# A change to a kernel

A Trainium2 kernel in raw Bass. Each change is traced through the code before it is run; then its result is given, and at the end why.

## The inputs

From the reference program:

~~~python
kernel_name = 'mk_decoder_postln_d2_seqx_r4_bc47c2'
~~~

The reference program's inputs, by name, type and shape:

~~~text
x: float32 [8, 100, 256]
ctx_1024: float32 [8, 361, 256]
mask_Bx1xSxS2_ik1: int32 [8, 1, 100, 361]
L0_attn_Wa_w: float32 [64, 256]
L0_attn_Wa_b: float32 [64]
L0_attn_B_w: float32 [64, 256]
L0_attn_C_w: float32 [256, 64]
L0_attn_D_w: float32 [256, 256]
L0_xattn_Wq: float32 [256, 256]
L0_xattn_bq: float32 [256]
L0_xattn_Wk: float32 [256, 256]
L0_xattn_bk: float32 [256]
L0_xattn_Wv: float32 [256, 256]
L0_xattn_bv: float32 [256]
L0_xattn_Wo: float32 [256, 256]
L0_xattn_bo: float32 [256]
L0_ffn_gate_w: float32 [8, 256]
L0_ffn_expert_w: float32 [8, 256, 256]
L0_ffn_expert_b: float32 [8, 256]
L0_ffn_combine_w: float32 [256, 256]
L1_attn_norm_w: float32 [4, 256]
L1_attn_W_in: float32 [4, 1024, 256]
L1_attn_conv_w: float32 [4, 512, 4]
L1_attn_conv_b: float32 [4, 512]
L1_attn_W_x: float32 [4, 96, 512]
L1_attn_W_dt: float32 [4, 512, 64]
L1_attn_b_dt: float32 [4, 512]
L1_attn_A_log: float32 [4, 512, 16]
L1_attn_D: float32 [4, 512]
L1_attn_W_out: float32 [4, 256, 512]
L1_xattn_Wq: float32 [256, 256]
L1_xattn_bq: float32 [256]
L1_xattn_Wk: float32 [256, 256]
L1_xattn_bk: float32 [256]
L1_xattn_Wv: float32 [256, 256]
L1_xattn_bv: float32 [256]
L1_xattn_Wo: float32 [256, 256]
L1_xattn_bo: float32 [256]
L1_ffn_clip_x: float32 [1]
L1_ffn_clip_down: float32 [1]
L1_ffn_w_gate: float32 [704, 256]
L1_ffn_w_up: float32 [704, 256]
L1_ffn_w_down: float32 [256, 704]
~~~

## The kernel

This version passes the check below. Parts that the changes do not touch are left out, as marked.

~~~python
from contextlib import ExitStack
import concourse.bass as bass
from concourse import mybir
ALU = mybir.AluOpType
ACT = mybir.ActivationFunctionType
F32 = mybir.dt.float32
BF16 = mybir.dt.bfloat16
I32 = mybir.dt.int32
AX = mybir.AxisListType
RMAX = bass.bass_isa.ReduceOp.max
B, S, D = 8, 100, 256
SK = 361
T = B * S
# ... lines 14 to 16 left out
H, DK = 16, 16
KC = 3
# ... lines 19 to 23 left out
RK, NS, DC = 64, 16, 4
G = 2
GB = B // G
GT = GB * S
I = 704
IC = 8
IP = I // IC
QMAX = 127.0
# ... lines 32 to 35 left out
ROUND = 12582912.0
# ... lines 37 to 42 left out
QUAD = 4
QUADS = H // QUAD
# ... lines 45 to 150 left out
        self.eng, self.sem, self.n = eng, sem, 0
# ... lines 152 to 186 left out
        self.zt = region.take(2, D)
# ... lines 188 to 194 left out
def decoder(nc, inp, out):
    ctx = ExitStack()
    with ctx:
        def sem(name):
            return ctx.enter_context(nc.semaphore(name))
# ... lines 200 to 203 left out
        x_tok = sb("x_tok", [S, B, D])
# ... lines 205 to 215 left out
        stat8 = stat[:, :, :].rearrange("p a (h c) -> p (a h) c", h=2)
# ... lines 217 to 289 left out
        xT5 = ffn.take(KD, T)
        xqT = ffn.take(KD, T, dtype=BF16)
# ... lines 292 to 294 left out
        hh = ffn.take(IC, T)
        hq = ffn.take(IC, T, dtype=BF16)
        sil = ffn.take(DEEP, GT)
        sdb = ffn.take(D)
        fo = ffn.take(4, D)
# ... lines 300 to 303 left out
        ld_attn, ld_moe, ld_ffn = (sem(n) for n in ("ld_attn", "ld_moe", "ld_ffn"))
# ... lines 305 to 308 left out
        n_stat, n_step, n_root = sem("n_stat"), sem("n_step"), sem("n_root")
# ... lines 310 to 319 left out
        PEAKS_AT = (H + 3, 2 * H + 11, 4 * H + 3)
# ... lines 321 to 329 left out
        def ended(g, name):
            yield from (b for b in fin(g, AT[name][0]) if b < B - 1)
            yield from (b for b in fin(g, AT[name][1]) if b == B - 1)
        def keys_at(g, layer):
            for c in range(KD):
# ... lines 335 to 338 left out
                for b in pre(g, AT["1K"][c]):
                    if b > 0:
                        yield b, c
        def values_at(g, layer):
            for kc in range(KC):
                if layer == 1:
                    for b in pre(g, AT["1V"][kc]):
                        yield b, kc
                    continue
                for b in pre(g, AT["V0"][kc]):
                    if b == 0:
                        yield b, kc
                for b in pre(g, AT["V"][kc]):
                    if b > 0:
                        yield b, kc
        def quad_steps(n):
            return range(QUAD * n, QUAD * n + QUAD)
        def has_head(v):
            return 0 <= v < B * H
        def has_quad(n):
            return 0 <= n < B * QUADS
        class Attn:
            def __init__(self, layer, rows):
# ... lines 362 to 371 left out
                self.zt = rows.zt
# ... lines 373 to 389 left out
                self.x_ready, self.y_ready = sem(n + "x_ready"), sem(n + "y_ready")
# ... lines 391 to 393 left out
                self.so_free = sem(n + "so_free")
                self.mask_ready = sem(n + "mask_ready")
                self.out_ready = sem(n + "out_ready")
                self.place = {k: n for n, k in enumerate(self.order())}
# ... lines 398 to 403 stand in the diff
                            for b, kc in values_at(g, 1):
                                yield b, f"V{kc}"
                            for b in pre(g, AT["1XT"]):
                                yield b, "XT"
                            for b in pre(g, AT["1Q"]):
                                yield from ((b, "Q0"), (b, "Q1"))
                            for b in ended(g, "1O"):
                                yield b, "O"
                            for b in ended(g, "1FT"):
# ... lines 413 to 419 stand in the diff
                for g in self.steps:
                    n, i = divmod(g - QUAD, QUAD)
                    if i and has_quad(n):
                        yield n // QUADS, f"T{n % QUADS}{i - 1}"
                    for b, c in keys_at(g, self.layer):
                        yield b, f"K{c}"
                    for b, kc in values_at(g, self.layer):
                        yield b, f"V{kc}"
                    for b in pre(g, AT["Q"]):
                        yield from ((b, "Q0"), (b, "Q1"))
                    if g == AHEAD["pT"]:
                        yield from ((0, "mT0"), (0, "mT1"))
                    for e in range(2 * CD):
                        if g == AHEAD["pX"][e]:
                            yield 0, f"mX{e}"
                    if g == AHEAD["pB"]:
                        yield 0, "mDB"
                    for c in range(CD):
                        if g == AHEAD["pD"][c]:
                            yield 0, f"mD{c}"
                    for name in ("SM", "O", "XT", "LG"):
                        for b in fin(g, AT[name]):
                            yield b, name
                    for j in range(E // 2):
                        for b in fin(g, AT["E"][j]):
                            yield b, f"E{j}"
                    for name in ("MT", "CM"):
                        for b in fin(g, AT[name]):
                            yield b, name
# ... lines 449 to 478 left out
        attn = [Attn(0, front_rows), Attn(1, back_rows)]
# ... lines 480 to 505 left out
        def step(ins):
            vstep.mark(ins)
            vstep.settle()
# ... lines 509 to 511 left out
        norms = Norms()
        def norm_start(par, z, whole=True, table=stat):
            V = nc.vector
            st = table[0:S, par]
# ... lines 516 to 523 left out
        def norm_root(pool, par, many=1, table=stat):
            G_ = nc.gpsimd
            st = table[0:S, par:par + many]
# ... lines 527 to 538 left out
            G_.tensor_tensor(y, y, t, ALU.mult).then_inc(n_root, 1)
        def norm_end(dve, par, z, dst, done, again=False):
            norms.ended += not again
            st = stat[0:S, par]
            dve.wait_ge(n_root, norms.ended)
            nc.vector.tensor_scalar(dst, z, st[:, 6:7], st[:, 9:10], ALU.subtract, ALU.mult).then_inc(done, 1)
        def norm_end_pool(pool, par, z, dst, done):
            pool.wait_ge(n_root, norms.rooted)
            st = stat[0:S, par]
            nc.gpsimd.tensor_scalar(dst, z, st[:, 6:7], st[:, 9:10], ALU.subtract, ALU.mult).then_inc(done, 1)
# ... lines 549 to 588 left out
        def pe_scores(pe, a, n):
# ... lines 590 to 599 left out
            wait(pe, a.exp_ready if a.layer == 0 else a.max_ready, n * QUAD)
# ... lines 601 to 604 left out
        def pe_probs(pe, a, n, r):
            b, qd = divmod(n, QUADS)
            name = f"T{qd}{r}"
            a.wait_free(pe, b, name)
            for k in range(QUAD):
                i, kc = divmod(r * QUAD + k, KC)
                if k == 0 or kc == 0:
                    if a.layer == 0:
                        pe.wait_ge(a.prob_ready[i // 2], 2 * n + i % 2 + 1)
                    else:
                        pe.wait_ge(a.exp_ready, n * QUAD + i + 1)
                last = nc.tensor.transpose(ps[:, a.bank(b, name), k * S:(k + 1) * S],
                                           a.es[0:S, (n * QUAD + i) % 8, kc * P:(kc + 1) * P], ident[0:S, 0:S])
            last.then_inc(a.prod_full, 1)
        def pe_values(pe, a, n):
            b, qd = divmod(n, QUADS)
            for r in range(KC):
                a.wait_read(pe, b, f"T{qd}{r}")
# ... lines 623 to 682 left out
        def pe_attn(pe, a, steps):
            for g in steps:
                n, i = divmod(g, QUAD)
                if i == 0:
                    if has_quad(n):
                        pe_scores(pe, a, n)
                    if has_quad(n - 2):
                        pe_values(pe, a, n - 2)
                elif has_quad(n - 1):
                    pe_probs(pe, a, n - 1, i - 1)
# ... lines 693 to 696 left out
                if a.layer == 0:
# ... lines 698 to 713 left out
                    for b in fin(g, AT["XT"]):
                        pe.wait_ge(a.x_ready, b + 1)
# ... lines 716 to 724 left out
                    for b in fin(g, AT["CM"]):
                        pe_combine(pe, a, b, b % 2)
        def pe_attn_last(pe, a):
            for n in LAST_QUADS:
                if has_quad(n):
# ... lines 730 to 735 stand in the diff
                    for b, c in keys_at(g, 1):
                        pe_k(pe, a, b, b % 2, c)
                    for b, kc in values_at(g, 1):
                        pe_v(pe, a, b, b % 2, kc)
                    for b in pre(g, AT["1XT"]):
# ... lines 741 to 745 left out
                    for b in ended(g, "1O"):
                        pe_o(pe, a, b, b % 2)
                    if g == H * B + 6:
                        pe_ffn_weights(pe)
                    for b in ended(g, "1FT"):
                        pe.wait_ge(a.x_ready, b + 1)
# ... lines 752 to 758 stand in the diff
            if YBEHIND[b] is not None:
                pe.wait_ge(z1_ready, YBEHIND[b] + 1)
            for k in range(KD):
                mm(ps[0:S, YBANK[b], 0:D], xT0[:, k, b * S:(b + 1) * S], dw_[:, k, :], k == 0, False)
        def pe_xt(pe, b):
# ... lines 764 to 766 left out
            elif b == 0:
                pe.wait_ge(h_ready, G)
                pe.wait_ge(consts, N_CONST)
            for k in range(KD):
                last = nc.tensor.transpose(ps[:, 2 + b % 2, k * S:(k + 1) * S], x_tok[:, b, k * P:(k + 1) * P],
                                           ident[0:S, 0:S])
            last.then_inc(xt_full, 1)
        def act_k(act, a, b, par, c):
            n = f"K{c}"
            a.wait_full(act, b, n)
            if c == 0:
                wait(act, a.s_full, (b - 1) * QUADS)
            nc.scalar.activation(a.kT[:, par, c], ps[:, a.bank(b, n), 0:SK], ACT.Identity,
                                 bias=bk[:, c:c + 1], scale=1.0).then_inc(a.freed(b, n), 1)
        def act_exp(act, a, v):
            n, i = divmod(v, QUAD)
            act.wait_ge(a.max_ready, 2 * n + i // 2 + 1)
            nc.scalar.activation(a.es[0:S, v % 8, 0:SK], ps[0:S, i, 0:SK], ACT.Exp,
                                 bias=hstat[0:S, n % 2, 0, i:i + 1], scale=1.0,
                                 accum_out=hstat[0:S, n % 2, 1, i:i + 1]).then_inc(a.exp_ready, 1)
        def sum_at(n, i):
            c, e = divmod(n % QUADS, 2)
            k = 8 * c + 2 * i + 1 - e
            return slice(k, k + 1)
        def act_exp_last(act, a, v):
            n, i = divmod(v, QUAD)
            act.wait_ge(a.max_ready, v + 1)
            e = a.es[0:S, v % 8, 0:SK]
            nc.scalar.activation(e, e, ACT.Exp, bias=hstat[0:S, n % 2, 0, i:i + 1], scale=-1.0,
                                 accum_out=rsum[0:S, n // QUADS % 2, sum_at(n, i)]).then_inc(a.exp_ready, 1)
        def act_probs(act, a, n, r):
            b, qd = divmod(n, QUADS)
            name = f"T{qd}{r}"
            a.wait_full(act, b, name)
            wait(act, a.av_full, n - 1)
            nc.scalar.activation(a.aT[:, n % 2, r * QUAD * S:(r + 1) * QUAD * S], ps[:, a.bank(b, name), 0:QUAD * S],
                                 ACT.Copy).then_inc(a.freed(b, name), 1)
        def act_turn(act, a, b, name, dst, scale=1.0):
            a.wait_full(act, b, name)
            nc.scalar.activation(dst, ps[:, a.bank(b, name), 0:KD * S], ACT.Copy, scale=scale).then_inc(a.freed(b, name), 1)
        def act_attn(act, a, steps):
            for g in steps:
                n, i = divmod(g, QUAD)
                for b in fin(g, AT["C"]):
                    act.wait_ge(a.av_full, (b + 1) * QUADS)
                    w = QUADS // a.share * S
# ... lines 813 to 815 left out
                if i and has_quad(n - 1):
                    act_probs(act, a, n - 1, i - 1)
                for b, c in keys_at(g, a.layer):
                    act_k(act, a, b, b % 2, c)
                if a.layer == 0:
# ... lines 821 to 849 left out
                    for b in fin(g, AT["LG"]):
                        st = stat[0:S, b % 2]
                        act.wait_ge(a.lg_ready, b + 1)
                        nc.scalar.activation(probs[0:S, b % 2], ps[0:S, a.bank(b, "LG"), 0:E], ACT.Exp,
                                             bias=st[:, 12:13], scale=1.0,
                                             accum_out=st[:, 13:14]).then_inc(a.freed(b, "LG"), 1)
                    for j in range(E // 2):
                        for b in fin(g, AT["E"][j]):
                            a.wait_full(act, b, f"E{j}")
                            wait(act, a.so_free, b * 4 + j - 1)
                            nc.scalar.activation(so[0:S, j % 2], ps[0:S, a.bank(b, f"E{j}"), :], ACT.Tanh,
                                                 scale=0.5).then_inc(a.th_ready, 1)
                    if g == AHEAD["aU"]:
                        am_unit(act, 0)
                    for b in fin(g, AT["MT"]):
                        act_turn(act, a, b, "MT", mxT[:, b % 2], 0.5)
        def act_attn_last(act, a):
            for n in LAST_QUADS:
# ... lines 868 to 873 stand in the diff
                            am_keep(act, ROUNDS - 1, 1, h)
                    for b, c in keys_at(g, 1):
                        act_k(act, a, b, b % 2, c)
                    for b in pre(g, AT["1XT"]):
                        act_turn(act, a, b, "XT", a.x2T[:, b % 2])
                    if g == H * B + 8:
                        act_ffn_weights(act)
                    for b in ended(g, "1FT"):
                        a.wait_full(act, b, "FT")
                        nc.scalar.activation(xT5[:, :, b * S:(b + 1) * S],
                                             ps[:, a.bank(b, "FT"), 0:KD * S].rearrange("p (k t) -> p k t", k=KD),
# ... lines 885 to 896 stand in the diff
            act.wait_ge(xt_full, b + 1)
            nc.scalar.activation(qT_in[:, :, b * S:(b + 1) * S],
                                 ps[:, 2 + b % 2, 0:KD * S].rearrange("p (k t) -> p k t", k=KD),
                                 ACT.Copy).then_inc(xt_ready, 1)
        def gp_residual(pool, a, b):
            pool.wait_ge(a.in_ready, b + 1)
            nc.gpsimd.tensor_tensor(x_tok[:, b, :], a.x1[0:S, b % 2], bob[:, :], ALU.add).then_inc(xo2, 1)
        def pool_attn(pool, a):
            for g in a.steps:
                n, i = divmod(g, QUAD)
                if a.layer == 0:
                    for b in pre(g, AT["xo"]):
                        pool.wait_ge(xt_full, b + 1)
                        nc.gpsimd.tensor_tensor(x_tok[:, b, :], x_tok[:, b, :], bob[:, :], ALU.add).then_inc(xo_ready, 1)
# ... lines 911 to 916 left out
                    if g == AHEAD["gD"]:
                        pool.wait_ge(a.x_ready, B)
# ... lines 919 to 926 left out
                else:
                    for b in pre(g, AT["1x"]):
                        norm_root(pool, b % 2)
                        norm_end_pool(pool, b % 2, a.x1[0:S, b % 2], a.x1[0:S, b % 2], a.in_ready)
                    for b in pre(g, AT["1xe"]):
# ... lines 932 to 938 stand in the diff
            G_ = nc.gpsimd
            def cast(k, n):
                G_.tensor_scalar(exp3[:, k], exb, 1.0, 1.0, ALU.mult, ALU.mult).then_inc(a_bias, 1)
                pool.wait_ge(a_bias, n)
            def left(k, n):
                G_.tensor_tensor(exb, exb, exp3[:, k], ALU.subtract).then_inc(a_bias, 1)
# ... lines 945 to 952 left out
        def pool_front(pool):
# ... lines 954 to 957 left out
            pool_attn(pool, attn[0])
# ... lines 959 to 961 left out
        def dve_v(dve, a, b, par, kc):
            n = f"V{kc}"
            r = rows(kc)
            a.wait_full(dve, b, n)
            if kc == 0:
                wait(dve, a.av_full, (b - 1) * QUADS)
# ... lines 968 to 972 left out
            nc.vector.tensor_tensor(v, ps[0:r, a.bank(b, n), 0:D].rearrange("p (h d) -> p h d", h=per),
                                    bvb[0:r, :].rearrange("p (h d) -> p h d", h=per), ALU.add).then_inc(a.freed(b, n), 1)
        def dve_q(dve, a, b, par):
            for c in range(KD):
                n = f"Q{c}"
                a.wait_full(dve, b, n)
                nc.vector.scalar_tensor_tensor(
                    a.qm[:, par, 2 * c:2 * c + 2],
                    ps[:, a.bank(b, n), 0:S].rearrange("p (o t) -> p o t", o=1).to_broadcast([P, 2, S]), bq[:, c:c + 1],
                    head_rows[:, :].rearrange("p (h o) -> p h o", o=1).to_broadcast([P, 2, S]), ALU.add,
                    ALU.mult).then_inc(a.freed(b, n), 1)
        def dve_scale(dve, a, n, i, k):
            dve.wait_ge(a.exp_ready, n * QUAD + i + k)
            st = hstat[0:S, n % 2]
            step(nc.vector.reciprocal(st[:, 2, i:i + k], st[:, 1, i:i + k]))
            for j in range(i, i + k):
                e = a.es[0:S, (n * QUAD + j) % 8, 0:SK]
                nc.vector.tensor_scalar(e, e, st[:, 2, j:j + 1], CLIP_EPS, ALU.mult,
                                        ALU.max).then_inc(a.prob_ready[j // 2], 1)
        def dve_masked(dve, a, n):
            b = n // QUADS
            if n % QUADS == 0:
                dve.wait_ge(a.mask_ready, b + 1)
            dve.wait_ge(a.s_full, n + 1)
            for i in range(QUAD):
# ... lines 998 to 1006 left out
        def dve_context(dve, a, b):
            dve.wait_ge(a.av_full, (b + 1) * QUADS)
# ... lines 1009 to 1031 left out
        def dve_gates(dve, a, b, par):
            st = stat[0:S, par]
# ... lines 1034 to 1044 left out
            nc.vector.scalar_tensor_tensor(pr, st[:, 16:24], float(TOP), pr, ALU.is_lt, ALU.mult).then_inc(gates_ready, 1)
            dve.wait_ge(gates_ready, b + 1)
        def dve_mix(dve, a, b, par, j):
            m, pr = mx[0:S, par], probs[0:S, par]
            dve.wait_ge(a.th_ready, b * 4 + j + 1)
            nc.vector.scalar_tensor_tensor(so[0:S, j % 2], so[0:S, j % 2], 1.0, ps[0:S, a.bank(b, f"E{j}"), :],
                                           ALU.add, ALU.mult).then_inc(a.freed(b, f"E{j}"), 1)
            a.wait_read(dve, b, f"E{j}")
            for e in (2 * j, 2 * j + 1):
# ... lines 1054 to 1057 left out
                ins = nc.vector.scalar_tensor_tensor(m, src, pr[:, e:e + 1], m, ALU.mult, ALU.add)
# ... lines 1059 to 1063 left out
        def dve_resid(dve, a, b):
# ... lines 1065 to 1067 left out
            nc.vector.tensor_tensor(z, ps[0:S, a.bank(b, "O"), 0:D], x_tok[:, b, :],
                                    ALU.add).then_inc(a.freed(b, "O"), 1)
            a.wait_read(dve, b, "O")
            if a.layer == 1:
                dve.wait_ge(a.in_ready, min(b + 3, B))
                wait(dve, a.x_ready, b - 1)
            norm_start(b % 2, z)
        def query_rows(dve, a, b):
# ... lines 1076 to 1082 left out
            wait(dve, a.x_ready, b - 3)
            norm_start(b % 2, t)
        def dve_attn(dve, a, steps):
            V = nc.vector
            for g in steps:
                if a.layer == 0:
                    dve_quad(dve, a, g)
                elif g % QUAD == 0 and has_quad(g // QUAD):
                    dve_masked(dve, a, g // QUAD)
# ... lines 1092 to 1100 left out
                if a.layer == 0:
# ... lines 1102 to 1110 left out
                    for b in fin(g, AT["N1e"]):
                        norm_end(dve, b % 2, a.zt[0:S, b % 2], a.x2[0:S, b % 2], a.x_ready)
                    for b in fin(g, AT["LG"]):
                        a.wait_full(dve, b, "LG")
                        V.tensor_reduce(stat[0:S, b % 2, 12:13], ps[0:S, a.bank(b, "LG"), 0:E], AX.X, ALU.max,
                                        negate=True).then_inc(a.lg_ready, 1)
                    for b in fin(g, AT["G"]):
# ... lines 1118 to 1121 left out
                    for b in fin(g, AT["N2"]):
                        z = a.zt[0:S, b % 2]
                        a.wait_full(dve, b, "CM")
                        V.tensor_tensor(z, ps[0:S, a.bank(b, "CM"), 0:D], a.x2[0:S, b % 2],
                                        ALU.add).then_inc(a.freed(b, "CM"), 1)
# ... lines 1127 to 1133 left out
                    for b in fin(g, AT["N2e"]):
                        norm_end(dve, b % 2, a.zt[0:S, b % 2], x_tok[:, b, :], a.y_ready)
                        dve.wait_ge(a.y_ready, b + 1)
                        V.tensor_copy(xm[:, b, :], x_tok[:, b, :]).then_inc(a.out_ready, 1)
                else:
                    for b in pre(g, AT["1x"]):
                        query_rows(dve, a, b)
# ... lines 1141 to 1152 stand in the diff
                        V.tensor_scalar(dgs[:, 1], ident[:, :], sd[:, 1:2], None, ALU.mult).then_inc(f_diag, 1)
                    for b in ended(g, "1A"):
                        dve.wait_ge(a.x_ready, b + 1)
                        V.tensor_reduce(axm[0:S, b:b + 1], x_tok[:, b, :], AX.X, ALU.max,
                                        apply_absolute_value=True).then_inc(a.out_ready, 1)
# ... lines 1158 to 1171 left out
        ROUNDS = G * NL
# ... lines 1173 to 1185 left out
        def p_bank(m, n):
            return attn[0].bank(0, "m" + n) if first(m, n) else 6 + place[m, n] % 2
        def p_full(eng, m, n):
            if first(m, n):
                attn[0].wait_full(eng, 0, "m" + n)
            else:
                eng.wait_ge(m_full, place[m, n] + 1)
        def p_free(eng, m, n):
            if first(m, n):
                attn[0].wait_free(eng, 0, "m" + n)
            else:
                wait(eng, m_free[place[m, n] % 2], place[m, n] // 2)
        def p_read(eng, m, n):
            if first(m, n):
                attn[0].wait_read(eng, 0, "m" + n)
            else:
                eng.wait_ge(m_free[place[m, n] % 2], place[m, n] // 2 + 1)
        def p_made(m, n):
            return attn[0].prod_full if first(m, n) else m_full
        def p_done(m, n):
            return attn[0].freed(0, "m" + n) if first(m, n) else m_free[place[m, n] % 2]
# ... lines 1207 to 1256 left out
        def mam_sync(sp):
# ... lines 1258 to 1260 left out
            attn[0].wait_full(sp, B - 1, "O")
            sp_rows_in(sp, 0, 0)
            sp.wait_ge(attn[0].out_ready, B)
# ... lines 1264 to 1276 left out
        def pm_turn(pe, m):
            pe.wait_ge(m_h, m + 1)
            for k in range(KD):
# ... lines 1280 to 1283 left out
                last.then_inc(p_made(m, f"T{k}"), 1)
        def pm_in(pe, m, e):
            if e == (2 if m else 0):
                pe.wait_ge(ld_w, 80 * (m // G + 1))
# ... lines 1288 to 1294 left out
        def pm_conv(pe, m, c):
            pe.wait_ge(m_taps, m // G + 1)
# ... lines 1297 to 1317 left out
        def pm_reduce(pe, unit):
# ... lines 1319 to 1326 left out
            if nq == NQ - 1:
                pe.wait_ge(m_skip, m // G + 1)
                last = mm(ps[:, 4 + c % 2, 0:GT], dgd[:, c], xc[m % G][:, c], False, True)
            last.then_inc(m_red, 1)
        def pm_out(pe, m, h):
            pe.wait_ge(ld_wo, 16 * (m // G + 1))
# ... lines 1333 to 1364 left out
        def guest_pool(pool, u):
            a = attn[1]
            if u == LAST["gZ"]:
# ... lines 1368 to 1370 left out
                nc.gpsimd.tensor_tensor(a.x1[0:S, 0], x_tok[:, 0, :], xm[:, 0, :], ALU.add).then_inc(guest_in, 1)
            if u == LAST["gX"]:
                norm_root(pool, 0)
                pool.wait_ge(n_root, norms.rooted)
                st = stat[0:S, 0]
# ... lines 1376 to 1429 left out
        def am_square_first(act):
            act.wait_ge(attn[0].out_ready, GB)
# ... lines 1432 to 1438 left out
        def am_tap(act, c):
            p_read(act, 0, f"X{c}")
            nc.scalar.activation(xc[0][:, c], dx[:, c], ACT.Identity, bias=cvb[:, c:c + 1],
                                 scale=cvw[:, DC * c + DC - 1:DC * c + DC]).then_inc(m_acc, 1)
        def am_raw_step(act, c):
            n = f"D{c}"
            p_full(act, 0, n)
            nc.scalar.activation(delta[0][:, c], ps[:, p_bank(0, n), 0:GT], ACT.Identity, bias=bdt[:, c:c + 1],
                                 scale=1.0).then_inc(p_done(0, n), 1)
# ... lines 1448 to 1451 left out
        def am_square(act, m, g):
            if m < 2:
                act.wait_ge(attn[0].out_ready, B)
# ... lines 1455 to 1462 left out
            nc.scalar.activation(msq[0:S, 8:12], msq[0:S, 4:8], ACT.Exp, scale=-0.5).then_inc(m_rs, 1)
# ... lines 1464 to 1478 left out
        def am_turned(act, m):
            act.wait_ge(ld_w, 80 * (m // G + 1))
            for k in range(KD):
                n = f"T{k}"
                p_full(act, m, n)
                nc.scalar.activation(hT[:, k], ps[:, p_bank(m, n), 0:GT], ACT.Identity,
                                     scale=nw[:, k:k + 1]).then_inc(p_done(m, n), 1)
        def am_conv(act, m, g, c):
            n = f"X{c}"
            p_full(act, m, n)
            nc.scalar.activation(xc[g][:, c], ps[:, p_bank(m, n), 0:GT], ACT.Identity, bias=cvb[:, c:c + 1],
                                 scale=cvw[:, DC * c + DC - 1:DC * c + DC]).then_inc(m_acc, 1)
# ... lines 1491 to 1494 left out
        def am_conv_out(act, m, g, c):
            n = f"Y{c}"
            p_full(act, m, n)
            nc.scalar.activation(xc[g][:, c], ps[:, p_bank(m, n), 0:GT], ACT.Identity, bias=cvb[:, c:c + 1],
                                 scale=1.0).then_inc(p_done(m, n), 1)
        def am_taps(act, m, l, c):
# ... lines 1501 to 1503 left out
            for k in range(DC):
                last = nc.scalar.activation(taps[:, c - 2, k], ident[:, :], ACT.Identity,
                                            scale=cvw[:, DC * c + k:DC * c + k + 1])
# ... lines 1507 to 1530 left out
        def am_soft(act, m, g, c):
            n = f"D{c}"
            p_full(act, m, n)
            nc.scalar.activation(delta[g][:, c], ps[:, p_bank(m, n), 0:GT], ACT.Softplus, bias=bdt[:, c:c + 1],
                                 scale=1.0).then_inc(p_done(m, n), 1)
        def am_rates(act, l):
            act.wait_ge(ld_w, 80 * (l + 1))
            nc.scalar.activation(aneg[:, l % 2], alog, ACT.Exp).then_inc(m_alog, 1)
# ... lines 1539 to 1621 left out
        def gm_rstd(pool, m):
# ... lines 1623 to 1625 left out
            nc.gpsimd.tensor_scalar(t, s[:, 0:4], 1.0 / D, LN_EPS, ALU.mult, ALU.add).then_inc(m_rstd, 1)
# ... lines 1627 to 1630 left out
            nc.gpsimd.tensor_scalar(tmp, tmp, -0.5, 1.5, ALU.mult, ALU.add).then_inc(m_rstd, 1)
            pool.wait_ge(m_rstd, 5 * m + 4)
            nc.gpsimd.tensor_tensor(nrm4[0:S, :], r0, tmp, ALU.mult).then_inc(m_rstd, 1)
        def gm_root_first(pool):
# ... lines 1635 to 1638 left out
            nc.gpsimd.tensor_scalar(t, s[:, 0:4], 1.0 / D, LN_EPS, ALU.mult, ALU.add).then_inc(m_root, 1)
# ... lines 1640 to 1646 left out
            nc.gpsimd.tensor_scalar(tmp, tmp, -0.5, 1.5, ALU.mult, ALU.add).then_inc(m_root, 1)
# ... lines 1648 to 1652 left out
        def gm_delta(pool, m, g, c):
# ... lines 1654 to 1660 left out
            nc.gpsimd.memset(delta[g][:, c].rearrange("p (b t) -> p b t", b=GB)[:, :, 0:1], RESET).then_inc(m_first, 1)
# ... lines 1662 to 1678 left out
        def mam_pool(pool):
            pool.wait_ge(attn[0].out_ready, B)
# ... lines 1681 to 1702 left out
        def vm_conv(dve, m, g, c0):
            dve.wait_ge(m_acc, 2 * m + CD)
            for s in range(1, DC):
                for c in (c0, c0 + 1):
# ... lines 1707 to 1710 left out
                    ins = nc.vector.scalar_tensor_tensor(a3, x3, cvw[:, k:k + 1], a3, ALU.mult, ALU.add)
# ... lines 1712 to 1717 left out
        def vm_conv_first(dve, c0):
            dve.wait_ge(m_acc, c0 + 2)
            for s in range(1, DC):
                for c in (c0, c0 + 1):
# ... lines 1722 to 1724 left out
                    ins = nc.vector.scalar_tensor_tensor(a3, x3, cvw[:, k:k + 1], a3, ALU.mult, ALU.add)
# ... lines 1726 to 1731 left out
        def vm_first(dve):
            attn[0].wait_read(dve, B - 1, "E3")
            dve.wait_ge(m_bx, 1)
        def vm_half(dve, unit, h):
            nq = unit % NQ
            k = 2 * unit + h
            w = slice(h * 2 * GT, (h + 1) * 2 * GT)
# ... lines 1739 to 1741 left out
            if on_dve(unit):
                nc.vector.tensor_tensor_scan(a, a, bx[:, unit % BX, w], 0.0, ALU.mult, ALU.add).then_inc(m_scan, 1)
# ... lines 1744 to 1746 left out
            else:
                nc.vector.tensor_tensor_scan(y, a, bx[:, unit % BX, w], 0.0, ALU.mult, ALU.add).then_inc(m_scan, 1)
# ... lines 1749 to 1753 left out
        def vm_y(dve, m, c):
            l, g = divmod(m, G)
# ... lines 1756 to 1761 left out
        def mam_dve(dve):
            dve.wait_ge(attn[0].out_ready, B)
            for m in range(ROUNDS):
                g = m % G
# ... lines 1766 to 1781 left out
        axm = sb("axm", [P, B])
        xo2 = sem("xo2")
        def attn1_sync(sp):
            a = attn[1]
            sp.wait_ge(m_y2, CD * (ROUNDS - 1))
            for b in range(2):
                load_ctx(sp, a, b, b)
            sp.wait_ge(m_y2, CD * ROUNDS)
            for dst, name in ((wg_f[0:IP], "w_gate"), (wu_f[0:IP], "w_up"), (wd_f, "w_down")):
                sp.dma_start(dst, inp[name]).then_inc(ld_ffn, 16)
# ... lines 1792 to 1798 stand in the diff
        def attn1_pe(pe):
            pe_attn_last(pe, attn[1])
        def attn1_act(act):
            act_attn_last(act, attn[1])
        def attn1_pool(pool):
            a = attn[1]
# ... lines 1805 to 1812 left out
        def attn1_dve(dve):
            a = attn[1]
            dve.wait_ge(m_zero, 2)
            dve_attn(dve, a, a.steps)
        clip = sb("clip", [P, 2])
        f_sig, f_wq, f_wt, f_wtc, f_amax, f_amaxed, f_xq = (sem(n) for n in (
            "f_sig", "f_wq", "f_wt", "f_wtc", "f_amax", "f_amaxed", "f_xq"))
        f_turned, f_top, f_xr, f_sg = (sem(n) for n in ("f_turned", "f_top", "f_xr", "f_sg"))
# ... lines 1821 to 1826 stand in the diff
        sg, su = wsc[0:IP, 0:8], wsc[0:IP, 8:16]
        rg, ru = wsc[0:IP, 16:24], wsc[0:IP, 24:32]
        sd, rd = wsc[:, 32:34], wsc[:, 34:36]
        sx, rx, shx, rhx = (wsc[:, k:k + 1] for k in (36, 37, 38, 39))
        amx_in, amx_out = wsc[:, 40:42], wsc[:, 42:44]
        hmx = wsc[0:IP, 44:60]
        unround, top = wsc[:, 60:61], wsc[0:1, 61:63]
        zpair = (back_rows.zt[0:S], back_rows.x1[0:S], back_rows.x2[0:S])
        def pe_ffn_weights(pe):
            for t, (q, name) in enumerate(((wg_q, 1), (wu_q, 2))):
                pe.wait_ge(f_wq, 2 * name)
                for k in range(KD):
                    o = ps[:, 2 * t + k, :].bitcast(BF16)
                    for c in range(IC):
                        last = nc.tensor.transpose(o[:, c * IP:(c + 1) * IP], q[0:IP, c, k * P:(k + 1) * P],
                                                   identb[0:IP, 0:IP])
                    last.then_inc(f_wt, 1)
            pe.wait_ge(f_wq, 6)
            for half in range(2):
                pe.wait_ge(f_wtc, half + 1)
                o = ps[0:IP, half, :].bitcast(BF16)
                for c in range(4):
                    for k in range(KD):
                        last = nc.tensor.transpose(o[:, c * D + k * P:c * D + (k + 1) * P],
                                                   wd_q[:, k, (4 * half + c) * IP:(4 * half + c + 1) * IP],
                                                   identb[:, :])
                last.then_inc(f_wt, 1)
        def pe_peak(pe, k):
            pe.wait_ge(f_amax, k + 1)
            nc.tensor.transpose(ps[0:1, 7, 0:P], amx_in[:, k:k + 1], ident[:, :]).then_inc(f_turned, 1)
            pe.wait_ge(f_top, k + 1)
            mm(ps[:, 7, P:P + 1], ones_row[:, :], top[:, k:k + 1], True, True).then_inc(f_amaxed, 1)
        def ffn_pe(pe):
            pe.wait_ge(attn[1].out_ready, B)
            attn[1].wait_read(pe, B - 1, "FT")
# ... lines 1862 to 1867 left out
            for n in range(FU):
                g, c = divmod(n, IC)
                if c == 0:
                    pe.wait_ge(f_xq, g + 1)
                wait(pe, f_sil, n - DEEP + 1)
                wait(pe, f_h, n - DEEP + 1)
                for w, bank in ((wgT, n % DEEP), (wuT, DEEP + n % DEEP)):
                    for k in range(KD):
                        last = mm(ps[0:IP, bank, 0:GT], w[:, k, c * IP:(c + 1) * IP],
                                  xqT[:, k, g * GT:(g + 1) * GT], k == 0, k == KD - 1)
                last.then_inc(f_gu, 1)
# ... lines 1879 to 1885 stand in the diff
                    last = mm(ps[0:S, 2 + b % 4, 0:D], hq[0:IP, c, b * S:(b + 1) * S], wdT[0:IP, c, :],
                              c == 0, c == IC - 1)
                last.then_inc(f_down, 1)
        def act_ffn_weights(act):
            for j in range(4):
                act.wait_ge(f_wt, j + 1)
                w = (wgT, wuT)[j // 2]
                nc.scalar.activation(w[:, j % 2], ps[:, j, :].bitcast(BF16)[:, 0:I], ACT.Copy).then_inc(f_wtc, 1)
            for half in range(2):
# ... lines 1895 to 1923 stand in the diff
                st = stat8[0:S, b]
# ... lines 1925 to 1938 stand in the diff
                                        ALU.mult).then_inc(f_mean, 1)
                pool.wait_ge(f_mean, p + 1)
                nc.gpsimd.tensor_scalar(st[:, :, 11:12], st[:, :, 10:11], -1.0, 0.0, ALU.mult,
                                        ALU.add).then_inc(f_shift, 1)
        weights = ((wg_f[0:IP], wg_q[0:IP], sg, rg, IC), (wu_f[0:IP], wu_q[0:IP], su, ru, IC),
                   (wd_f, wd_q, sd, rd, KD))
        def weight_scale(dve, w):
            f, _, scale, inv, _ = weights[w]
            if w == 0:
                dve.wait_ge(ld_ffn, 16 * 4)
            step(nc.vector.tensor_reduce(scale, f, AX.X, ALU.max, apply_absolute_value=True))
            step(nc.vector.tensor_scalar(scale, scale, 1.0 / QMAX, None, ALU.mult))
            nc.vector.reciprocal(inv, scale).then_inc(f_scaled, 1)
        def quantise_piece(pool, k):
            G_ = nc.gpsimd
            w, k = divmod(k, 6)
            half, pass_ = divmod(k, 3)
            f, q, _, inv, n = weights[w]
            h = slice(half * n // 2, (half + 1) * n // 2)
            if pass_ == 0:
                pool.wait_ge(f_scaled, w + 1)
                for c in range(half * n // 2, (half + 1) * n // 2):
                    last = G_.tensor_scalar(f[:, c], f[:, c], inv[:, c:c + 1], ROUND, ALU.mult, ALU.add)
                last.then_inc(f_round, 1)
            elif pass_ == 1:
                pool.wait_ge(f_round, 2 * w + half + 1)
                G_.tensor_scalar(f[:, h], f[:, h], ROUND + QMAX, ROUND - QMAX - 1, ALU.min, ALU.max).then_inc(f_clamp, 1)
            else:
                pool.wait_ge(f_clamp, 2 * w + half + 1)
                G_.tensor_scalar(q[:, h], f[:, h], -ROUND, 1.0, ALU.add, ALU.mult).then_inc(f_wq, 1)
        def dve_peak(dve, k):
            dve.wait_ge(f_turned, k + 1)
# ... lines 1971 to 1977 stand in the diff
        def h_peak(dve, n):
            g, c = divmod(n, IC)
            dve.wait_ge(f_h, n + 1)
            vstep.mark(nc.vector.tensor_reduce(hmx[:, n:n + 1], hh[0:IP, c, g * GT:(g + 1) * GT], AX.X, ALU.max,
# ... lines 1982 to 1989 stand in the diff
            attn[1].wait_read(dve, B - 1, "FT")
            for g in range(G):
                x = xT5[:, :, g * GT:(g + 1) * GT]
                step(V.tensor_scalar(x, x, rx, ROUND, ALU.mult, ALU.add))
                V.tensor_scalar(x, x, ROUND + QMAX, ROUND - QMAX - 1, ALU.min, ALU.max).then_inc(f_xr, 1)
                if g == 0:
                    vstep.mark(V.tensor_scalar(su, su, sx[0:IP], None, ALU.mult))
                    V.tensor_scalar(sg, sg, sx[0:IP], None, ALU.mult).then_inc(f_sg, 1)
            vstep.settle()
            for n in range(FU):
                g, c = divmod(n, IC)
                h = hh[0:IP, c, g * GT:(g + 1) * GT]
                dve.wait_ge(f_sil, n + 1)
                V.scalar_tensor_tensor(h, ps[0:IP, DEEP + n % DEEP, 0:GT], su[:, c:c + 1], sil[0:IP, n % DEEP],
                                       ALU.mult, ALU.mult).then_inc(f_h, 1)
                if n:
                    h_peak(dve, n - 1)
            h_peak(dve, FU - 1)
            vstep.settle()
# ... lines 2009 to 2018 stand in the diff
                k = 2 * (p % 2)
                z = zpair[p % 3]
                dve.wait_ge(f_down, 2 * p + 2)
                wait(dve, f_out, 2 * p - 4)
                V.tensor_tensor(z, ps[0:S, 2 + k:4 + k, 0:D],
                                sdb[0:S, :].rearrange("p (o d) -> p o d", o=1).to_broadcast([S, 2, D]),
                                ALU.mult).then_inc(f_z, 1)
                dve.wait_ge(f_z, p + 1)
# ... lines 2027 to 2032 stand in the diff
            sp.dma_start(xT0[:, :, 0:GT], inp["xT"][:, :, 0:GT]).then_inc(ld_ab, 16)
            sp.dma_start(wa, inp["WaT"]).then_inc(ld_ab, 16)
            sp.dma_start(wb, inp["BwT"]).then_inc(ld_ab, 16)
            sp.dma_start(xT0[:, :, GT:T], inp["xT"][:, :, GT:T]).then_inc(ld_x1, 16)
# ... lines 2037 to 2039 left out
            sp.dma_start(x_tok[:, :, :], inp["x_tok"]).then_inc(ld_tok, 16)
            sp.dma_start(exb, inp["exb"].rearrange("o (p c) -> (o p) c", p=P)).then_inc(ld_exb, 16)
            sp.dma_start(front_rows.ctxT[:, 0], inp["ctxT"][0]).then_inc(attn[0].ctx_in[0], 16)
# ... lines 2043 to 2046 left out
            load_ctx(sp, attn[0], 1, 1)
# ... lines 2048 to 2051 left out
            ctx_rest(sp, attn[0])
# ... lines 2053 to 2055 left out
        def _(pe):
            for g in range(G):
# ... lines 2058 to 2061 left out
                t = slice(g * GT, (g + 1) * GT)
# ... lines 2063 to 2069 left out
            for b in range(B):
                pe.wait_ge(h_ready, b // GB + 1)
# ... lines 2072 to 2076 left out
            a = attn[0]
# ... lines 2078 to 2087 left out
        def _(act):
            a = attn[0]
            act.wait_ge(consts, 5)
            nc.scalar.activation(warm[0:1, 0:1], cst[0:1, 1:2], ACT.Sigmoid)
            act.wait_ge(ld_wab, 16)
            act.wait_ge(consts, N_CONST)
            for g in range(G):
                act.wait_ge(ab_full, g + 1)
                nc.scalar.activation(
                    dec[0:NST, g * GT:(g + 1) * GT].rearrange("p (b t) -> p b t", b=GB)[:, :, 1:S],
                    ps[0:NST, 2 * g, 0:GT].rearrange("p (b t) -> p b t", b=GB)[:, :, 1:S],
                    ACT.Sigmoid, bias=wab[0:NST, 0:1], scale=1.0).then_inc(dec_ready, 1)
# ... lines 2100 to 2145 left out
        def _(dve):
# ... lines 2147 to 2149 left out
            for g in range(G):
                dve.wait_ge(dec_ready, g + 1)
                t = slice(g * GT, (g + 1) * GT)
                nc.vector.tensor_tensor_scan(hst[0:NST, t], dec[0:NST, t], ps[0:NST, 2 * g + 1, 0:GT], 0.0,
                                             ALU.mult, ALU.add).then_inc(h_ready, 1)
            dve.wait_ge(ld_tok, 16)
            for b in range(B):
# ... lines 2157 to 2159 left out
                nc.vector.tensor_tensor(z, ps[0:S, YBANK[b], 0:D], x_tok[:, b, :], ALU.add).then_inc(z1_ready, 1)
# ... lines 2161 to 2230 left out
~~~

## The check

Each version is built for the chip and then run in the instruction-level simulator with its race detector on. The run must end, and the outputs must be finite and agree with the reference within bounds. A version can fail by a data race, a semaphore race, a deadlock, NaN or inf, wrong values, a read of memory that it has not written, or a refusal by the build. The simulator fills memory that was never written with NaN and refuses most reads of bytes that still belong to an earlier tile.

## Change 1, to the kernel above

~~~diff
--- before.py
+++ after.py
@@ -398,6 +398,9 @@
             def order(self):
                 if self.layer == 1:
                     for n in LAST_QUADS:
+                        if n == B * QUADS:
+                            for r in range(KC):
+                                yield B - 1, f"T{QUADS - 1}{r}"
                         for g in quad_steps(n):
                             for b, c in keys_at(g, 1):
                                 yield b, f"K{c}"
@@ -413,7 +416,7 @@
                                 yield b, "FT"
                             for b in fin(g, AT["1R"]):
                                 yield b, "RS"
-                        if has_quad(n - 1):
+                        if has_quad(n - 1) and n < B * QUADS:
                             for r in range(KC):
                                 yield (n - 1) // QUADS, f"T{(n - 1) % QUADS}{r}"
                     return
@@ -730,6 +733,9 @@
                     pe_scores(pe, a, n)
                 if n < 2:
                     pm_out(pe, ROUNDS - 1, n)
+                if n == B * QUADS:
+                    for r in range(KC):
+                        pe_probs(pe, a, n - 1, r)
                 if has_quad(n - 2):
                     pe_values(pe, a, n - 2)
                 for g in quad_steps(n):
@@ -752,7 +758,7 @@
                         pe_turn(pe, a, b, "FT", x_tok[:, b, :])
                     for b in fin(g, AT["1R"]):
                         pe_spread(pe, a, b)
-                if has_quad(n - 1):
+                if has_quad(n - 1) and n < B * QUADS:
                     for r in range(KC):
                         pe_probs(pe, a, n - 1, r)
         def pe_direct(pe, b):
@@ -868,6 +874,11 @@
                 for g in quad_steps(n)[:3]:
                     if has_head(g):
                         act_exp_last(act, a, g)
+                        if n == B * QUADS - 1:
+                            act_probs(act, a, n - 1, g % QUAD)
+                if n == B * QUADS:
+                    for r in range(KC):
+                        act_probs(act, a, n - 1, r)
                 for g in quad_steps(n):
                     for h in range(2):
                         if g == AT["1k"][h]:
@@ -885,12 +896,15 @@
                                              ACT.Copy).then_inc(a.freed(b, "FT"), 1)
                 if has_head(QUAD * n + 3):
                     act_exp_last(act, a, QUAD * n + 3)
+                if n == 2 * QUADS:
+                    act.wait_ge(ld_ffn, 16 * 4)
+                    nc.scalar.activation(clip[:, :], clip[:, :], ACT.Exp, scale=-1.0).then_inc(f_sig, 1)
                 for g in quad_steps(n):
                     for b in fin(g, AT["1R"]):
                         a.wait_full(act, b, "RS")
                         nc.scalar.activation(a.cT[:, b % 2, KD * S:2 * KD * S], ps[:, a.bank(b, "RS"), 0:KD * S],
                                              ACT.Copy).then_inc(a.freed(b, "RS"), 1)
-                if has_quad(n - 1):
+                if has_quad(n - 1) and n < B * QUADS - 1:
                     for r in range(KC):
                         act_probs(act, a, n - 1, r)
         def act_xt(act, b):
@@ -932,7 +946,8 @@
                         gp_residual(pool, a, b)
                     for b in ended(g, "1N"):
                         norm_root(pool, b % 2)
-                        norm_end_pool(pool, b % 2, a.zt[0:S, b % 2], x_tok[:, b, :], a.x_ready)
+                        if b < B - 1:
+                            norm_end_pool(pool, b % 2, a.zt[0:S, b % 2], x_tok[:, b, :], a.x_ready)
                     if g in PIECES_AT:
                         quantise_piece(pool, PIECES_AT.index(g))
         def pool_bias_parts(pool):
@@ -1141,12 +1156,21 @@
                         norms.ended += 1
                     for b in ended(g, "1N"):
                         dve_resid(dve, a, b)
-                        norms.ended += 1
+                        if b < B - 1:
+                            norms.ended += 1
+                        else:
+                            step(V.memset(amx_in, 0.0))
+                            step(V.memset(unround, -ROUND))
+                            norm_end(dve, b % 2, a.zt[0:S, b % 2], x_tok[:, b, :], a.x_ready)
                     for b in pre(g, AT["1Q"]):
                         dve_q(dve, a, b, b % 2)
                     for w in range(3):
                         if g == PEAKS_AT[w]:
                             weight_scale(dve, w)
+                    if g == PEAKS_AT[2]:
+                        dve.wait_ge(f_sig, 1)
+                        step(V.tensor_scalar(clip[:, :], clip[:, :], 1.0, None, ALU.add))
+                        step(V.reciprocal(clip[:, :], clip[:, :]))
                     if g == H * (B - 1) + 10:
                         step(V.memset(onesf[:, :], 1.0))
                         vstep.mark(V.tensor_scalar(dgs[:, 0], ident[:, :], sd[:, 0:1], None, ALU.mult))
@@ -1792,7 +1816,10 @@
             sp.dma_start(clip[:, :], inp["clip"].to_broadcast([P, 2])).then_inc(ld_ffn, 16)
             ctx_rest(sp, a)
             for b in range(B):
-                sp.wait_ge(f_out, b + 1)
+                if b < B - 2:
+                    sp.wait_ge(f_out, b + 1)
+                else:
+                    sp.wait_ge(f_ended, b - B + 3)
                 sp.dma_start(out[b], fo[0:S, b % 4]).then_inc(f_stored[b % 4], 16)
             for k in range(4):
                 sp.wait_ge(f_stored[k], 16 * B // 4)
@@ -1821,6 +1848,7 @@
         f_gu, f_sil, f_h, f_r1, f_r2, f_hq = (sem(n) for n in ("f_gu", "f_sil", "f_h", "f_r1", "f_r2", "f_hq"))
         f_diag, f_sdb, f_sdr, f_down, f_z, f_out = (sem(n) for n in ("f_diag", "f_sdb", "f_sdr", "f_down", "f_z", "f_out"))
         f_mean, f_shift = sem("f_mean"), sem("f_shift")
+        f_ended = sem("f_ended")
         f_scaled, f_round, f_clamp = sem("f_scaled"), sem("f_round"), sem("f_clamp")
         f_stored = [sem(f"f_stored{k}") for k in range(4)]
         FU = G * IC
@@ -1879,7 +1907,7 @@
             pe_peak(pe, 1)
             for b in range(B):
                 if b % GB == 0:
-                    pe.wait_ge(f_hq, IC * (b // GB + 1))
+                    pe.wait_ge(f_hq, IC // 2 * (b // GB + 1))
                 if b >= 4:
                     pe.wait_ge(f_z, b // 2 - 1)
                 for c in range(IC):
@@ -1895,29 +1923,26 @@
                 act.wait_ge(f_wt, 5 + half)
                 nc.scalar.activation(wdT[0:IP, 4 * half:4 * half + 4].rearrange("p c d -> p (c d)"),
                                      ps[0:IP, half, :].bitcast(BF16), ACT.Copy).then_inc(f_wtc, 1)
+        def chunk_pair(rows_, n):
+            g, c = divmod(n, IC // 2)
+            return rows_[0:IP, 2 * c:2 * c + 2, g * GT:(g + 1) * GT]
         def ffn_act(act):
-            act.wait_ge(ld_ffn, 16 * 4)
-            nc.scalar.activation(clip[:, :], clip[:, :], ACT.Sigmoid).then_inc(f_sig, 1)
             table(act, SET_SILU)
+            for g in range(G):
+                act.wait_ge(f_xr, g + 1)
+                nc.scalar.activation(xqT[:, :, g * GT:(g + 1) * GT], xT5[:, :, g * GT:(g + 1) * GT], ACT.Identity,
+                                     bias=unround, scale=1.0).then_inc(f_xq, 1)
+            act.wait_ge(f_sg, 1)
             for n in range(FU):
-                if n in (0, 2):
-                    g = n // 2
-                    act.wait_ge(f_xr, g + 1)
-                    nc.scalar.activation(xqT[:, :, g * GT:(g + 1) * GT], xT5[:, :, g * GT:(g + 1) * GT], ACT.Identity,
-                                         bias=unround, scale=1.0).then_inc(f_xq, 1)
-                if n == 0:
-                    act.wait_ge(f_sg, 1)
                 act.wait_ge(f_gu, n + 1)
                 wait(act, f_h, n - DEEP + 1)
                 nc.scalar.activation(sil[0:IP, n % DEEP], ps[0:IP, n % DEEP, 0:GT], ACT.Silu,
                                      scale=sg[:, n % IC:n % IC + 1]).then_inc(f_sil, 1)
-            for n in range(FU):
-                g, c = divmod(n, IC)
-                t = slice(g * GT, (g + 1) * GT)
-                act.wait_ge(f_r2, n + 1)
-                nc.scalar.activation(hq[0:IP, c, t], hh[0:IP, c, t], ACT.Identity, bias=unround[0:IP],
-                                     scale=1.0).then_inc(f_hq, 1)
-            for b in range(B):
+            for n in range(FU // 2):
+                act.wait_ge(f_r1, n + 1)
+                nc.scalar.activation(chunk_pair(hq, n), chunk_pair(hh, n), ACT.Identity, bias=unround[0:IP],
+                                     scale=1.0).then_inc(f_r2, 1)
+            for b in range(B - 2):
                 act.wait_ge(f_shift, b // 2 + 1)
                 if b >= 4:
                     act.wait_ge(f_stored[b % 4], 16 * (b // 4))
@@ -1925,14 +1950,10 @@
                 nc.scalar.activation(fo[0:S, b % 4], zpair[b // 2 % 3][:, b % 2], ACT.Identity, bias=st[:, 11:12],
                                      scale=st[:, 9:10]).then_inc(f_out, 1)
         def ffn_pool(pool):
-            for n in range(FU):
-                g, c = divmod(n, IC)
-                t = slice(g * GT, (g + 1) * GT)
-                pool.wait_ge(f_r1, n + 1)
-                nc.gpsimd.tensor_scalar(hh[0:IP, c, t], hh[0:IP, c, t], ROUND + QMAX, ROUND - QMAX - 1, ALU.min,
-                                        ALU.max).then_inc(f_r2, 1)
             for p in range(B // 2):
                 norm_root(pool, 2 * p, 2, stat8)
+                if p == B // 2 - 1:
+                    break
                 st = stat8[0:S, 2 * p:2 * p + 2]
                 pool.wait_ge(n_root, norms.rooted)
                 nc.gpsimd.tensor_tensor(st[:, :, 10:11], st[:, :, 6:7], st[:, :, 9:10],
@@ -1971,7 +1992,6 @@
             nc.vector.tensor_reduce(top[:, k:k + 1], ps[0:1, 7, 0:P], AX.X, ALU.max).then_inc(f_top, 1)
         def activation_scale(dve, k, scale, inv):
             dve.wait_ge(f_amaxed, k + 1)
-            dve.wait_ge(f_sig, 1)
             step(nc.vector.scalar_tensor_tensor(scale, ps[:, 7, P:P + 1], 1.0 / QMAX, clip[:, k:k + 1], ALU.mult,
                                                 ALU.mult))
             step(nc.vector.reciprocal(inv, scale))
@@ -1982,8 +2002,6 @@
                                                apply_absolute_value=True))
         def ffn_dve(dve):
             V = nc.vector
-            step(V.memset(amx_in, 0.0))
-            step(V.memset(unround, -ROUND))
             V.tensor_reduce(amx_in[0:S, 0:1], axm[0:S, :], AX.X, ALU.max).then_inc(f_amax, 1)
             dve_peak(dve, 0)
             activation_scale(dve, 0, sx, rx)
@@ -2009,10 +2027,14 @@
             V.tensor_reduce(amx_in[0:IP, 1:2], hmx, AX.X, ALU.max).then_inc(f_amax, 1)
             dve_peak(dve, 1)
             activation_scale(dve, 1, shx, rhx)
-            for n in range(FU):
-                g, c = divmod(n, IC)
-                h = hh[0:IP, c, g * GT:(g + 1) * GT]
-                V.tensor_scalar(h, h, rhx[0:IP], ROUND, ALU.mult, ALU.add).then_inc(f_r1, 1)
+            for n in range(FU // 2 + 2):
+                if n < FU // 2:
+                    h = chunk_pair(hh, n)
+                    V.tensor_scalar(h, h, rhx[0:IP], ROUND, ALU.mult, ALU.add).then_inc(f_r1, 1)
+                if n >= 2:
+                    dve.wait_ge(f_r2, n - 1)
+                    h = chunk_pair(hq, n - 2)
+                    V.tensor_scalar(h, h, QMAX, -QMAX - 1, ALU.min, ALU.max).then_inc(f_hq, 1)
             dve.wait_ge(f_sdb, 1)
             step(V.tensor_scalar(sdb[0:S, :], ps[0:S, 6, 0:D], shx[0:S], None, ALU.mult))
             for p in range(B // 2):
@@ -2027,6 +2049,12 @@
                 step(V.tensor_tensor(z, z, x_tok[:, 2 * p:2 * p + 2, :], ALU.add))
                 for b in range(2):
                     norm_start(2 * p + b, z[:, b], b == 1, stat8)
+            for b in (B - 2, B - 1):
+                st = stat8[0:S, b]
+                dve.wait_ge(n_root, norms.begun)
+                dve.wait_ge(f_stored[b % 4], 16 * (b // 4))
+                V.tensor_scalar(fo[0:S, b % 4], zpair[b // 2 % 3][:, b % 2], st[:, 6:7], st[:, 9:10], ALU.subtract,
+                                ALU.mult).then_inc(f_ended, 1)
         block = ctx.enter_context(nc.Block())
         @block.sync
         def _(sp):
~~~

### Trace

1. Hunks in order.
- `order()` and `pe_attn_last`: T31 products move to the start of iteration n=32.
- `act_attn_last`: T30 copies go between exps at n=31, T31 copies to the start of n=32, and an Exp on `clip` (`f_sig`) to n=8.
- Pool/DVE: the last normalisation (b=7) ends on DVE. The `amx_in` and `unround` memsets move into that branch, and the `clip` add/reciprocal go to g=67.
- Sync: stores 6 and 7 wait on the new semaphore `f_ended`.
- `ffn_pe`: `f_hq` is counted in pairs.
- `ffn_act`, `ffn_pool`, `ffn_dve`: quantisation of `hh`/`hq` in eight chunk pairs, clamp after the cast on DVE; the last two outputs on DVE. Removed: the `f_sig` wait, and two `step(V.memset(...))` at the head of `ffn_dve`.

2. Product order. QUADS=4, B=8, so B*QUADS=32. `order()` yields T(31) r=0..2 first at n=32. PE calls `pe_probs(pe, a, 31, r)` after the score slot and before `pe_values(30)` and the step products. The old tail site is guarded by `n < B * QUADS` in both places, so places agree and nothing is doubled.

3. Does ACT block PE at n=31? ACT does exp 124, then copies T30.0, which PE issues at the tail of its iteration 31. If an ACT-freed product of that iteration shared a bank with a T30 product, the two would block each other. `pre` products would need batch 8, so at most late products of batch 6 (such as FT) remain. The AT offsets and `bank` are left out, so no cycle can be shown from the print. For T31: exp 127 is issued at n=31 before PE needs it, and `wait(act, a.av_full, 30)` is met by values(29), issued by PE at n=31. `aT` slot 31%2=1 is not the slot of values(30). No fault shown.

4. `clip`. ACT at n=8 waits `ld_ffn` 64: three weights plus clip, all issued before `ctx_rest`. DVE already needs the same 64 at g=19. At g=67 DVE waits `f_sig` 1, adds 1 and takes the reciprocal, each under `step`. 1/(1+exp(-x)) is the sigmoid. The removed `f_sig` wait in `activation_scale` is replaced by that wait. Closed.

5. Normalisation of b=7. Pool runs `norm_root`, DVE waits `n_root >= norms.ended`, then writes `x_tok[:, 7]` and increments `x_ready`. Can this eighth increment meet a wait meant for Pool's seventh? For b=6, `1A` on DVE waits `x_ready` 7. If that comes earlier in the DVE stream, as batch order suggests, the increment to 8 is ordered behind it. DVE's own read of `x_tok[:, 7]` in `dve_resid` is covered by `wait_read(dve, b, "O")`. Whether the hidden counter matches for the guest norm is not printed; both `1x` and `1N` add one per root.

6. Pair quantisation. FU=16, so FU//2=8. DVE n=0 and 1 only round. At n=2 it waits `f_r2` 1 and clamps pair 0; at n=9 it waits 8 and clamps pair 7. ACT waits `f_r1` n+1 and produces `f_r2`. PE waits `f_hq` 4, then 8, matching `IC // 2 * (b // GB + 1)`. `chunk_pair` n=7 gives g=1, c=3, chunks 6:8, columns 200:400, inside `hq`. Clamping after bf16: integers to 256 are exact and larger ones stay above 127, so the result is the same. Moving both `xqT` copies first needs only `f_xr` 2, which DVE reaches without anything from `ffn_act`. Sound.

7. Outputs 6 and 7. Sync: b=6 waits `f_ended` 1, b=7 waits 2. DVE waits `f_stored[2]` and `f_stored[3]` at 16, so outputs 2 and 3 have left the `fo` slots. zpair index 3%3=0 holds p=3, and the earlier `wait(dve, f_out, 2)` protects p=0. Pool calls `norm_root` for p=3 before `break`. `norms.begun` must count a pair once; its lines are left out, so no fault is claimed.

8. Waits that went with the removed memsets. `ffn_dve` now starts with `V.tensor_reduce(amx_in[0:S, 0:1], axm[0:S, :], AX.X, ALU.max).then_inc(f_amax, 1)`. Who wrote `axm`? In `dve_attn`, `V.tensor_reduce(axm[0:S, b:b + 1], x_tok[:, b, :], ...)` ends with `.then_inc(a.out_ready, 1)`, not with `step`. For b=7 this is the closing job of the DVE attention stream.

9. Before the change, two `step(...)` calls stood between that write and the read. Each marks a Vector instruction and settles on it, so Vector's in-order queue had retired the `axm[:, 7]` write first. After the change the memsets are in the `1N` branch, which precedes `1A` for b=7, since `1A` waits `x_ready` 8 incremented there. They no longer lie between write and read. No DVE wait on `out_ready` B is printed; PE has one in `ffn_pe`, DVE none.

10. Does queue order suffice? The Trainium skill's VectorE page states that the pipeline drain does not make a same-engine read-after-write safe: without a semaphore or an intervening op, a freshly written small column is read stale. `axm[:, 7]` is a [S, 1] column from a `tensor_reduce`, read by the next instruction. Lines 1158-1171 and the tail of the DVE block are left out and could hold a settle; the printed `attn1_dve` ends at `dve_attn` with none.

11. Weighing. Counts, slots and values in the quantisation and output tail hold. The ACT reordering and the `begun` counter rest on unprinted lines and show no fault. The printed lines show an unordered Vector write and read of `axm[:, 7]`, exposed by removing the two steps, on every schedule. The forecast is a data race there, with the hidden lines as the remaining doubt.

Verdict before the run: it fails with a data race (chance of passing: 35 in 100).

### Result

The version failed with a data race.

~~~text
RaceCondition: Single-core race (core 0)
READ(axm) without proper synchronization with prior op WRITE(axm) which is DVE instruction #1537, but this READ is only synchronized with DVE instructions through #1536.
Prior Instruction I-12968 : DVE TensorReduce wait:S[a1_x_ready]>=8 out=[dt.float32@axm_set+7:[[8, 100], [1, 1]]] in=[dt.float32@x_tok_set+1792:[[2048, 100], [1, 256]]] op=AluOpType.max axis=AxisListType.X apply_absolute_value=True  update:S[a1_out_ready]++1
Current Instruction I-12969 : DVE TensorReduce out=[dt.float32@arena_set+20424:[[45400, 100], [1, 1]]] in=[dt.float32@axm_set:[[8, 100], [1, 8]]] op=AluOpType.max axis=AxisListType.X  update:S[f_amax]++1
~~~

## Trying a fix

Steps 8 to 10 found it: I-12968 is the b=7 `axm` column write (`axm_set+7`) and I-12969 the `amx_in` reduction. That write is #1537; the read is covered through #1536. Waiting for `out_ready` at B supplies the missing edge.

~~~diff
--- before.py
+++ after.py
@@ -2003,4 +2003,5 @@
         def ffn_dve(dve):
             V = nc.vector
+            dve.wait_ge(attn[1].out_ready, B)
             V.tensor_reduce(amx_in[0:S, 0:1], axm[0:S, :], AX.X, ALU.max).then_inc(f_amax, 1)
             dve_peak(dve, 0)
~~~

Eight `axm` writes each add one to `out_ready`, so B is reached only after column 7 is written, and PE already waits for that count. All eight precede the wait in the Vector queue, so no deadlock is expected. The remaining risk is a second fault in the feed-forward tail, most likely the `norms.begun` count or the new quantisation order, which the race may have hidden. Chance of passing: 83 in 100.

The patched version passed the check.

The run confirms that the added wait closes the race and that no second fault follows in the simulator; the patched version was not run on a chip. It cures the fault: the wait counts the `axm` writes themselves. It gives up no part of the change; the quantisation, clamp and output hunks stay, though none was tested alone. The same wait could stand in `attn1_dve` after `dve_attn`; that placement was not run.

## Why change 1 failed

The message and the Trainium skill's VectorE page give the deciding rule: queue order and the drain do not make a same-engine read-after-write safe. Before the change, the settles of the two memset steps at the head of `ffn_dve` also covered the earlier write. The page measured stale reads on trn2 for a `[P,1]` statistic used as a scalar and for a tile's tail, so a chip could read a stale peak here.

The trace in hindsight. The forecast was right, and by the real cause. Steps 8 to 10 decided it: the removed memsets were followed to the waits that went with them.

Step 9 is false as worded: "No DVE wait on `out_ready` B is printed". `mam_dve` prints `dve.wait_ge(attn[0].out_ready, B)`. It concerns the other attention, so it does not protect this write; for `attn[1]` the failing version prints none on DVE.

Step 6 gives wrong columns. `GT` is `GB * S` = 400, so `chunk_pair` with n=7 and g=1 covers columns 400:800, not 200:400. That range ends at `T` = 800, so it still lies inside `hq` and the step's conclusion stands.

Step 10 words the skill page too broadly: the stale statistic measured there was read as a scalar operand, while here the column is read as part of a tensor. The step also left open a settle in hidden lines, a doubt that the message closes. Steps 3, 5 and 7 rested partly on left-out lines (banks, the guest norm, `begun`). The patched version passes, so in the simulator those places held.

To carry over. When a Vector instruction with its own completion wait is moved away from between two others, check whether that wait was also what ordered an earlier write on the same engine before a later read.
